# A change to a kernel

A Trainium2 kernel in raw Bass. Each change is traced through the code before it is run; then its result is given, and at the end why.

## The inputs

From the reference program:

~~~python
kernel_name = 'mk_gnn_resnorm_d2_gnn_r32_d3fb3a'
~~~

The reference program's inputs, by name, type and shape:

~~~text
x: float32 [3125, 128]
src: int32 [103125]
dst: int32 [103125]
edge_attr_64: float32 [103125, 64]
edge_weight: float32 [103125]
L1_gnn_W_node: float32 [128, 128]
L1_gnn_W_edge: float32 [128, 64]
L1_gnn_a: float32 [4, 96]
~~~

## The kernel

This version passes the check below. Parts that the changes do not touch are left out, as marked.

~~~python
from contextlib import ExitStack
import numpy as np
import concourse.bass as bass
from concourse import mybir
F32, BF16, F16, I32, I16 = (mybir.dt.float32, mybir.dt.bfloat16, mybir.dt.float16, mybir.dt.int32, mybir.dt.int16)
ALU, ACT = mybir.AluOpType, mybir.ActivationFunctionType
AX = mybir.AxisListType
P = 128
N, D, E, DE = 3125, 128, 103125, 64
H, HD = 4, 32
NB = -(-N // P)
NL = N - (NB - 1) * P
NP = NB * P
RS = 112
SH = 31
HE = SH * P
NH = -(-E // HE)
NG = NH // 2
SG = 2 * SH
NT = NH * SH
LP, LU = divmod(E - (NH - 1) * HE, SH)
RW = -(-E // P)
RF, RL = divmod(E, RW)
LAYERS = 3
GW = D + 2 * H
MW = D + H + 1
TBL = NP + 2 * P
EPS = 1e-5
BANK = 512
BPB = BANK // P
U = 64
HP = U // 2
W1, WR = 375, 275
assert W1 * WR == E and RF == P - 1 and RL >= U
HIP = NB + 1
REC = 6
NCH = -(-NB // 4)
PC = 5
NPC = NB // PC
RING = 6
UNITS = [(k, u, min(2, SH - u)) for k in range(2) for u in range(0, SH, 2)]
CHUNKS = [UNITS[i:i + BPB] for i in range(0, len(UNITS), BPB)]
NC = len(CHUNKS)
NE = NG * NC
EPRE = 3 * NC
EPB = 4
ER = 4
DR = 5
RR = 3
LB = 4
SETS = U // 4
UP = float(2 ** 14)
FAR = -float(2 ** 127)
GONE = 3.0e38
TPG = 5
SPH = -(-SH // TPG)
TG = -(-SH // 4)
CUT = (0, 12, 24, 25)
assert NE - EPRE == EPB * 20 and NPC * PC == NB
def build(nc, x, src, dst, edge_attr, edge_weight, w_node, w_edge, att, out):
    ctx = ExitStack()
    def dram(name, shape, dt):
        return nc.dram_tensor(name, shape, dt, kind="Internal").ap()
    rec_d = dram("rec_d", (P * RW + U, REC), BF16)
    adj = dram("adj", (NB, P, HIP * P), F32)
    lh_d = dram("lh_d", (NB, P, 2 * U * 2), BF16)
# ... lines 67 to 70 left out
    with ctx:
        def sb(name, shape, dt, c=ctx):
            return c.enter_context(nc.sbuf_tensor(name, shape, dt))
        ident, ones = sb("ident", [P, P], F32), sb("ones", [P, P], F32)
        iota_lo, iota_hi = sb("iota_lo", [P, P], BF16), sb("iota_hi", [P, HIP], BF16)
        Jb, J16 = sb("Jb", [P, U], BF16), sb("J16", [P, U], F16)
# ... lines 77 to 92 left out
        with ExitStack() as early:
# ... lines 94 to 106 left out
                nrow, rowf = sb("nrow", [P, NB], F32, c), sb("rowf", [P, NB], F32, c)
                cnt, offf = sb("cnt", [P, NB], F32, c), sb("offf", [P, NB], F32, c)
                rowi = sb("rowi", [P, NB], I32, c)
                drow = sb("drow", [P, DR, W1], I32, c)
            with ExitStack() as c:
                L = [sb(f"L{i}", [P, HP, P], BF16, c) for i in range(LB)]
                Hw = [sb(f"Hw{i}", [P, 3, HP, 2, HIP], BF16, c) for i in range(2)]
                Hh = sb("Hh", [P, 2, HP, HIP], BF16, c)
                recs = sb("recs", [P, RR, U, REC], BF16, c)
                Z = sb("Z", [P, 2, 5, P], BF16, c)
                dup = sb("dup", [P, 3, 5, U, 2], BF16, c)
                rows = [sb(f"rows{i}", [P, 8, BPB, P], F32, c) for i in range(2)]
        with ExitStack() as c:
            pieces = sb("pieces", [P, RING, PC, BANK], F32, c)
            yT, x1T = sb("yT", [P, 2, BANK], F32, c), sb("x1T", [P, 2, BANK], F32, c)
            xb = sb("xb", [P, NB, D], F32, c)
            src_t = sb("src_t", [P, NT], I32, c)
# ... lines 124 to 141 left out
            g_m, g_e = sb("g_m", [P, NB, H], F32, c), sb("g_e", [P, NB, H], F32, c)
            g_num = sb("g_num", [P, NB, MW], F32, c)
        mid.close()
        with ExitStack() as c:
            Att = [sb(f"Att{i}", [P, H * NB, P], F32, c) for i in range(2)]
            Lq = [sb(f"Lq{i}", [P, HP, P], F16, c) for i in range(2)]
            Hq = sb("Hq", [P, 2, HP, HIP], F16, c)
            Hx = [sb(f"Hx{i}", [P, 2, HP, H, HIP], F16, c) for i in range(2)]
            lhd = sb("lhd", [P, 3, 2, U, 2], BF16, c)
            zr = sb("zr", [P, 3, U, H], F32, c)
            am = sb("am", [P, 2, H, U], F32, c)
            am2, ex = sb("am2", [P, 2, H, U], F32, c), sb("ex", [P, 2, H, U], F32, c)
            Z16 = sb("Z16", [P, 2, 2, H, P], F16, c)
            wdup = sb("wdup", [P, 2, 2 * H, U, 2], F16, c)
            mx, sm = sb("mx", [P, 2, H], F32, c), sb("sm", [P, 3, H], F32, c)
            fm, fe = sb("fm", [P, 2, 2, H], F32, c), sb("fe", [P, 2, 2, H], F32, c)
            miss = sb("miss", [P, NB], F32, c)
            scale = sb("scale", [P, NB, H], F32, c)
            oT, on = sb("oT", [P, P], F32, c), sb("on", [P, D], F32, c)
        bank = [ctx.enter_context(nc.psum_tensor(f"bank{i}", [P, BANK], F32)) for i in range(8)]
# ... lines 162 to 171 left out
        s = {n: ctx.enter_context(nc.semaphore(n)) for n in names}
# ... lines 173 to 175 left out
        ANY_LAYERS = [("spmm", g_x[l], g_x[l + 1], 2) for l in range(LAYERS)]
        ANY_ATT = [("max", g_h, g_max, 3), ("sum", g_h, g_sum, 3)]
        passes = ANY_LAYERS + ANY_ATT
        def edge_tiles(eng, tiles, edges, signal):
            full = NH - 1
            split = lambda a: a.rearrange("p (h u) -> p h u", u=SH)
            eng.dma_start(split(tiles)[:, 0:full, :],
                          edges[0:full * HE].rearrange("(h p u) -> p h u", p=P, u=SH)).then_inc(signal, 16)
            last = edges[full * HE:E]
            eng.dma_start(tiles[0:LP, full * SH:NT], last[0:LP * SH].rearrange("(p u) -> p u", u=SH)).then_inc(signal, 16)
            eng.dma_start(tiles[LP:LP + 1, full * SH:full * SH + LU],
                          last[LP * SH:LP * SH + LU].rearrange("(o u) -> o u", o=1)).then_inc(signal, 16)
        def blocks_of(c):
            return range(4 * c, min(NB, 4 * c + 4))
        block = ctx.enter_context(nc.Block())
        @block.sync
        def _(sp):
            sp.wait_ge(s["clears"], 4)
            firsts = dst[0:E].rearrange("(r w) -> r w", w=W1)[:, 0:1]
            for k in range(3):
                r0, r1 = k * P, min(WR, (k + 1) * P)
                sp.dma_start(fcol[0:r1 - r0, k:k + 1], firsts[r0:r1, :], allow_slow_non_contiguous=True).then_inc(s["ld_f"], 16)
            def load_rows(a, t, n):
                sp.dma_start(a[0:RS, 0:RW], e_rows(t)[0:RS, :]).then_inc(s[n], 16)
                sp.dma_start(a[RS:RF, 0:RW], e_rows(t)[RS:RF, :]).then_inc(s[n], 16)
                sp.dma_start(a[RF:RF + 1, 0:RL], e_rest(t)).then_inc(s[n], 16)
# ... lines 202 to 207 left out
            for h in range(H):
                sp.dma_start(acat[h * HD:(h + 1) * HD, :, h], att[h, :].rearrange("(k d) -> d k", k=3),
                             allow_slow_non_contiguous=True).then_inc(s["ld_wt"], 16)
            sp.dma_start(wn[:, :], w_node).then_inc(s["ld_wt"], 16)
            for k in range(2):
                sp.dma_start(we2[:, k, :], w_edge).then_inc(s["ld_wt"], 16)
            def load_attr(g):
                buf, last = g % 2, g == NG - 1
                view = edge_attr[g * (SG * P):g * (SG * P) + (HE if last else SG * P), :]\
                    .rearrange("(k p u) d -> k p (u d)", p=P, u=SH)
                for k in range(1 if last else 2):
                    sp.dma_start(ea[:, buf, k, :, :].rearrange("p u d -> p (u d)"), view[k]).then_inc(s[f"ea{buf}"], 16)
                if last:
                    rest = edge_attr[(NH - 1) * HE:E, :]
                    sp.dma_start(ea[0:LP, buf, 1, :, :].rearrange("p u d -> p (u d)"),
                                 rest[0:LP * SH, :].rearrange("(p u) d -> p (u d)", u=SH)).then_inc(s[f"ea{buf}"], 16)
                    sp.dma_start(ea[LP:LP + 1, buf, 1, 0:LU, :].rearrange("p u d -> p (u d)"),
                                 rest[LP * SH:LP * SH + LU, :].rearrange("(o u) d -> o (u d)", o=1)).then_inc(s[f"ea{buf}"], 16)
# ... lines 226 to 235 left out
                .then_inc(s["rec_out"], 16)
            for g in range(2, EPRE // NC + 2):
                sp.wait_ge(s["eaT_ps"], (g - 1) * NC)
                load_attr(g)
            def store_dup(j):
                sp.wait_ge(s["dup_sb"], j + 1)
                sp.dma_start(lh_d[j, :, :], dup[:, j % 3, 0:2, :, :].rearrange("p q u k -> p (q u k)")).then_inc(s[f"dup{j % 3}"], 16)
            def adjacency():
                store_dup(0)
                store_dup(1)
                for j in range(NB):
                    if j + 2 < NB:
                        store_dup(j + 2)
                    g = (j + 9) // 2
                    if j % 2 == 1 and EPRE // NC + 2 <= g < NG:
                        sp.wait_ge(s["eaT_ps"], (g - 1) * NC)
                        load_attr(g)
                    sp.wait_ge(s["oct_sb"], 8 * (j + 1))
                    for c in range(2):
                        for d in range(2):
                            r0 = c * U + d * HIP
                            d0 = d * U + c * HP
                            sp.dma_start(adj[j, d0:d0 + HP, :].rearrange("d (i n) -> i d n", n=P),
                                         rows[j % 2][r0:r0 + HIP, :, :, :].rearrange("i o v n -> i (o v) n")).then_inc(s[f"adj{j % 2}"], 16)
            def load_piece(n):
                c, q = n // NPC % NCH, n % NPC
                if n >= RING:
                    sp.wait_ge(s["pc_used"], n - RING + 1)
                w = len(blocks_of(c)) * P
                sp.dma_start(pieces[:, n % RING, :, 0:w], adj[q * PC:(q + 1) * PC, :, c * BANK:c * BANK + w].rearrange("j p n -> p j n"))\
                    .then_inc(s[f"pc{n % RING}"], 16)
            def load_half(h):
                b = h % 4
                if h >= 4:
                    sp.wait_ge(s["p4_ps"], (h - 3) * SPH)
                sp.dma_start(lob[:, b, :], slp[0, h * SH:(h + 1) * SH, :].rearrange("(o t) e -> o (t e)", o=1)
                             .broadcast_to([P, HE])).then_inc(s[f"bc{b}"], 16)
                for v in range(4):
                    n = len(range(v, SH, 4))
                    sp.dma_start(hib[32 * v:32 * v + 32, b, 0:n, :], slp[1, h * SH + v:h * SH + v + 4 * n - 3:4, :]
                                 .rearrange("(o t) e -> o t e", o=1).broadcast_to([32, n, P])).then_inc(s[f"bh{b}"], 16)
            def layers():
                sp.wait_ge(s["elog_sb"], NG)
                sp.wait_ge(s["adj0"], 64 * (NB - NB // 2))
                sp.wait_ge(s["adj1"], 64 * (NB // 2))
                for k in range(3):
                    sp.wait_ge(s[f"dup{k}"], 16 * len(range(k, NB, 3)))
                for n in range(RING):
                    load_piece(n)
# ... lines 285 to 300 left out
            def store_half(h):
                sp.wait_ge(s["z_ready"], h + 1)
                a = elog[:, h * SH:(h + 1) * SH, :]
                n = P if h < NH - 1 else LP
                sp.dma_start(z_d[h * HE:h * HE + n * SH, :].rearrange("(p u) f -> p (u f)", u=SH),
                             a[0:n, :, :].rearrange("p u f -> p (u f)")).then_inc(s["z_out"], 16)
                if h == NH - 1:
                    sp.dma_start(z_d[E - LU:E, :].rearrange("(o u) f -> o (u f)", o=1),
                                 a[LP:LP + 1, 0:LU, :].rearrange("p u f -> p (u f)")).then_inc(s["z_out"], 16)
            def scores():
                sp.wait_ge(s["z_pad"], 1)
                sp.dma_start(z_d[E:E + U, :].rearrange("(o u) f -> o (u f)", o=1),
                             sel[0:1, 0:2, :, :].rearrange("p k u h -> p (k u h)")[:, 0:U * 2].rearrange("p (o n) -> p o n", o=1)
                             .broadcast_to([1, 2, U * 2])).then_inc(s["pad_out"], 16)
                for h in range(NH):
                    if h + 3 < NH:
                        load_half(h + 3)
                    store_half(h)
            def attention():
                for j in range(NB):
                    if j >= 3:
                        sp.wait_ge(s["hx_ready"], 2 * (j - 2))
                    else:
                        sp.wait_ge(s["z_out"], 16 * (NH + 1))
                    sp.dma_start(lhd[:, j % 3, :, :, :].rearrange("p q u k -> p (q u k)"), lh_d[j, :, :]).then_inc(s[f"lhd{j % 3}"], 16)
                for k in range(3):
                    b0, b1 = CUT[k], CUT[k + 1]
# ... lines 328 to 333 left out
            def any_path():
# ... lines 335 to 343 left out
                for t in g_x + [g_h, g_max, g_sum]:
                    w = t.shape[1]
                    sp.dma_start(t.rearrange("(p r) w -> p r w", p=P), g_zero[:, 0:w].rearrange("p (o w) -> p o w", o=1)
                                 .broadcast_to([P, TBL // P, w])).then_inc(s["g_zeroed"], 16)
                sp.wait_ge(s["g_zeroed"], 16 * (LAYERS + 4))
                sp.wait_ge(s["ld_x"], 48)
# ... lines 350 to 373 left out
        def _(pool):
# ... lines 375 to 393 left out
            pool.iota(iota_lo[:, :], pattern=[[1, P]], base=0, channel_multiplier=0,
                      allow_small_or_imprecise_dtypes=True).then_inc(c, 1)
            pool.iota(iota_hi[:, :], pattern=[[1, HIP]], base=0, channel_multiplier=0,
                      allow_small_or_imprecise_dtypes=True).then_inc(c, 1)
            turned = Jb[:, :].rearrange("p (o c v) -> p o c v", c=2, v=BPB)
            steps = [[-BPB, 8], [-HP, 2], [-1, BPB]]
# ... lines 400 to 407 left out
            pool.wait_ge(c, 14)
            pool.tensor_copy(J16[:, :], Jb[:, :]).then_inc(c, 1)
            for base, sign in ((0, 1), (31, -1)):
                pool.wait_ge(s["lane_set"], 1 + (sign < 0))
# ... lines 412 to 420 left out
            def adjacency():
                pool.wait_ge(s["off_ready"], 1)
                pool.wait_ge(s["rec_out"], 32)
                for j in range(NB):
                    if j >= RR:
                        pool.wait_ge(s["z_dve"], j - RR + 1)
                        pool.wait_ge(s["z_act"], j - RR + 1)
                    pool.indirect_dma_start(out=recs[:, j % RR, :, :].rearrange("p u f -> p (u f)"), out_offset=None, in_=rec_d,
                                            in_offset=bass.IndirectOffsetOnAxis(ap=off[:, j:j + 1], axis=0))\
                        .then_inc(s[f"recs{j % RR}"], 16)
            def attention():
                pool.wait_ge(s["z_out"], 16 * (NH + 1))
                for j in range(NB):
                    if j >= 3:
                        pool.wait_ge(s["s1_sb"], j - 2)
                    pool.indirect_dma_start(out=zr[:, j % 3, :, :].rearrange("p u f -> p (u f)"), out_offset=None, in_=z_d,
                                            in_offset=bass.IndirectOffsetOnAxis(ap=off[:, j:j + 1], axis=0))\
                        .then_inc(s[f"zr{j % 3}"], 16)
            def any_tiles(k):
                kind, table, result, gathers = passes[k]
                n0 = k * NT
                with pool.Fori(0, NT) as t:
                    pool.wait_ge(s["g_keys"], t + (n0 + 1))
                    pool.sem_inc(s["g_armed"], 1)
                    def gather(rows, t_, col, w):
                        pool.indirect_dma_start(out=rows[:, 0:w], out_offset=None, in_=t_,
                                                in_offset=bass.IndirectOffsetOnAxis(ap=g_ki[:, col:col + 1], axis=0))\
                            .then_inc(s[f"g_in{k}"], 16)
# ... lines 449 to 456 left out
                    pool.indirect_dma_start(out=result, out_offset=bass.IndirectOffsetOnAxis(ap=g_so[:, 0:1], axis=0),
                                            in_=g_new[:, 0:result.shape[1]], in_offset=None).then_inc(s["g_out"], 16)
                    pool.wait_ge(s["g_out"], t * 16 + (n0 + 1) * 16)
                    pool.sem_inc(s["g_done"], 1)
            def any_path():
# ... lines 462 to 470 left out
                pool.iota(g_trash[:, :], pattern=[[0, 1]], base=NP + P, channel_multiplier=1,
                          allow_small_or_imprecise_dtypes=True).then_inc(g, 1)
                pool.wait_ge(g, 6)
                pool.affine_select(out=g_low[:, :], in_=g_low[:, :], compare_op=ALU.is_ge, fill=0.0, base=-1,
# ... lines 475 to 490 left out
        def _(pe):
# ... lines 492 to 495 left out
            pe.matmul(bank[2][:, 0:H], we2[:, :, :].rearrange("p k d -> p (k d)"), acat[:, 2, :],
                      start=True, stop=True).then_inc(s["wt_ps"], 1)
            pe.wait_ge(s["diag_ready"], 1)
            pe.matmul(bank[3][:, 0:3 * P], ones[:, :], diag[:, :, :].rearrange("p k n -> p (k n)"), start=True, stop=True)\
                .then_inc(s["fb_ps"], 1)
            pe.wait_ge(s["bad_sb"], 1)
            pe.matmul(bank[4][:, 0:1], ones[:, :], bad[:, 2:3], start=True, stop=True).then_inc(s["bad_ps"], 1)
            pe.wait_ge(s["wt_sb"], 1)
            def logits(q):
                if q < NE:
                    g, ci = divmod(q, NC)
                    if ci == 0:
                        pe.wait_ge(s[f"ea{g % 2}"], (g // 2 + 1) * 32 + (16 if g == NG - 1 else 0))
                    if q >= 2:
                        pe.wait_ge(s["eaT_sb"], q - 1)
# ... lines 511 to 526 left out
            def turn_records(j):
                pe.wait_ge(s["z_dve"], j + 1)
                pe.wait_ge(s["z_act"], j + 1)
                if j >= 1:
                    pe.wait_ge(s["dup_sb"], j)
                else:
                    pe.wait_ge(s["wt_sb"], 1)
                for q in range(5):
                    m = pe.matmul(bank[2][:, q * U:(q + 1) * U], Z[:, j % 2, q, :], Jb[:, :], start=True, stop=True)
                m.then_inc(s["j_ps"], 1)
            def octet(n, o):
                m = 4 * n + o
                if o == 0:
                    pe.wait_ge(s["lh_ready"], n + 1)
                if m >= 2:
                    pe.wait_ge(s["oct_sb"], m - 1)
                for i in range(8):
                    c, v = i % 2, i // 2
                    pp = o * 8 + c * BPB + v
                    for k in range(3):
                        mm = pe.matmul(bank[m % 2][c * U:c * U + 2 * HIP, v * P:(v + 1) * P],
                                       Hw[n % 2][:, k, pp, :, :].rearrange("p d i -> p (d i)"), L[n % LB][:, pp, :],
                                       start=(k == 0), stop=(k == 2), tile_position=(0, c * U))
                mm.then_inc(s["oct_ps"], 1)
            def adjacency():
                turn_records(0)
                turn_records(1)
                q = EPRE
                for j in range(NB):
                    for hf in range(2):
                        n = 2 * j + hf
                        octet(n, 0)
                        if q < NE + 2:
                            logits(q)
                            q += 1
                        octet(n, 1)
                        if q < NE + 2:
                            logits(q)
                            q += 1
                        octet(n, 2)
                        octet(n, 3)
                        if hf == 0 and j + 2 < NB:
                            turn_records(j + 2)
            def chunk_turned(l, c):
                n = l * NCH + c
                pe.wait_ge(s["yT_sb"], n + 1)
                if 2 <= n < 2 * NCH + 2:
                    pe.wait_ge(s["xb_sb"], n - 1)
                elif n >= 2:
                    pe.wait_ge(s["y3_sb"], n - 2 * NCH - 1)
                for k, b in enumerate(blocks_of(c)):
                    m = pe.transpose(bank[2 + n % 2][:, k * P:(k + 1) * P], yT[:, n % 2, k * P:(k + 1) * P], ident[:, :])
                m.then_inc(s["yt_ps"], 1)
            def x1_turned(c):
                pe.wait_ge(s["x1_ready"], c + 1)
                if c >= 1:
                    pe.wait_ge(s["x1T_sb"], c)
                for k, b in enumerate(blocks_of(c)):
                    m = pe.transpose(bank[4][:, k * P:(k + 1) * P], xs[:, b, :], ident[:, :])
                m.then_inc(s["x1T_ps"], 1)
            def node_products(c):
                pe.wait_ge(s["x1T_sb"], c + 1)
                if c >= 1:
                    pe.wait_ge(s["h_sb"], c)
                for k, b in enumerate(blocks_of(c)):
                    m = pe.matmul(bank[5 + k // 2][:, k % 2 * GW:(k % 2 + 1) * GW], x1T[:, c % 2, k * P:(k + 1) * P], wext[:, :],
                                  start=True, stop=True)
                m.then_inc(s["h_ps"], 1)
# ... lines 595 to 628 left out
            def turn_sources():
                pe.wait_ge(s["lohi_sb"], 1)
                for k in range(2):
                    for q in range(7):
                        n = k * 7 + q
                        r = min(P, NT - q * P)
                        if n >= 4:
                            pe.wait_ge(s["slt_sb"], n - 3)
                        pe.transpose(bank[4 + n % 4][0:r, 0:P], lohi_f[:, k, q * P:q * P + r], ident[:, :]).then_inc(s["lohi_ps"], 1)
# ... lines 638 to 655 left out
            def turn_weights(j):
                pe.wait_ge(s["zhi_sb"], j + 1)
                pe.wait_ge(s["zlo_sb"], j + 1)
                if j >= 1:
                    pe.wait_ge(s["wdup_sb"], j)
                if j >= 3:
                    pe.wait_ge(s["fin_sb"], j - 2)
                for q in range(2 * H):
                    m = pe.matmul(bank[6][:, q * U:(q + 1) * U], Z16[:, j % 2, q // H, q % H, :], J16[:, :], start=True, stop=True)
                m.then_inc(s["q_ps"], 1)
            def weights_set(j, q):
                n, i = 2 * j + q // 8, 16 * j + q
                if q % 8 == 0:
                    pe.wait_ge(s["hx_ready"], n + 1)
                if i >= 3:
                    pe.wait_ge(s["set_sb"], i - 2)
                for v in range(4):
                    pp = q % 8 * 4 + v
                    for k in range(2):
                        for d in range(2):
                            rows = slice(d * U, (d + 1) * U)
                            m = pe.matmul(bank[i % 3 * 2 + d][:, v * H * NB:(v + 1) * H * NB].rearrange("p (h i) -> p h i", h=H),
                                          Lq[n % 2][rows, pp, :], Hx[n % 2][rows, k, pp, :, 0:NB], start=(k == 0), stop=(k == 1))
                m.then_inc(s["set_ps"], 1)
            def product(j, lo, hi):
                if lo == 0:
                    pe.wait_ge(s["set_sb"], 16 * (j + 1))
                    if j >= 1:
                        pe.wait_ge(s["oT_sb"], j)
                for i in range(lo, hi):
                    for h in range(H):
                        m = pe.matmul(bank[7][h * HD:(h + 1) * HD, 0:P], xa[:, i, h * HD:(h + 1) * HD], Att[j % 2][:, h * NB + i, :],
                                      start=(i == 0), stop=(i == NB - 1), tile_position=(0, h * HD))
                if hi == NB:
                    m.then_inc(s["pr_ps"], 1)
            def turn_result(j):
                pe.wait_ge(s["oT_sb"], j + 1)
                pe.wait_ge(s["wdup_sb"], min(NB, j + 3))
                if j >= 1:
                    pe.wait_ge(s["fin_sb"], j)
                pe.transpose(bank[6][:, 0:P], oT[:, :], ident[:, :]).then_inc(s["t_ps"], 1)
            def attention():
                pe.wait_ge(s["p4_sb"], NH * SPH)
                turn_weights(0)
                for j in range(NB + 2):
                    for q in range(SETS):
                        if j < NB:
                            weights_set(j, q)
                        if 1 <= j <= NB:
                            product(j - 1, q * NB // SETS, (q + 1) * NB // SETS)
                        if q == 2 and j >= 2:
                            turn_result(j - 2)
                        if q == 8 and j + 1 < NB:
                            turn_weights(j + 1)
            def any_tiles(k):
                kind = passes[k][0]
                w = {"spmm": D, "max": H * P, "sum": MW}[kind]
                n0 = k * NT
                with pe.Fori(0, NT) as t:
                    pe.wait_ge(s["g_keys"], t + (n0 + 1))
                    pe.matmul(bank[0][:, 0:P], ones[:, :], g_diag[:, 0, :], start=True, stop=True).then_inc(s["g_bc"], 1)
                    pe.wait_ge(s["g_msgs"], t + (n0 + 1))
                    if kind == "max":
# ... lines 719 to 722 left out
            def any_path():
# ... lines 724 to 728 left out
                for b in range(NB):
# ... lines 730 to 733 left out
                    if b:
                        pe.wait_ge(s["g_hs"], b)
                    pe.matmul(bank[3][:, 0:GW], g_x1T[:, :], wext[:, :], start=True, stop=True).then_inc(s["g_h"], 1)
                for k in range(LAYERS, len(passes)):
                    any_tiles(k)
# ... lines 739 to 748 left out
        def _(act):
# ... lines 750 to 758 left out
            act.wait_ge(s["ld_w"], 48)
            act.copy(rec[:, :, 2], w_r[:, :]).then_inc(s["wp1"], 1)
            act.wait_ge(s["fb_ps"], 1)
            act.copy(fbs[:, :], bank[3][:, 0:WR]).then_inc(s["fb_sb"], 1)
            act.wait_ge(s["wr1"], 1)
            act.copy(rec[:, :, 3], wt[:, 0, :]).then_inc(s["wp2"], 1)
            act.wait_ge(s["wr2"], 1)
            act.copy(rec[:, :, 4], wt[:, 1, :]).then_inc(s["wp3"], 1)
            def logits(q):
                if q < NE:
# ... lines 769 to 784 left out
            def split_records(j):
                act.wait_ge(s[f"recs{j % RR}"], 16 * (j // RR + 1))
                act.wait_ge(s["clean"], 1)
                if j >= 2:
                    act.wait_ge(s["j_ps"], j - 1)
                for d in range(2):
                    rows = slice(d * U, (d + 1) * U)
                    m = act.copy(Z[rows, j % 2, 0:2, d * U:(d + 1) * U], recs[rows, j % RR, :, 0:2].rearrange("p u f -> p f u"))
                m.then_inc(s["z_act"], 1)
            def duplicate(j):
                act.wait_ge(s["j_ps"], j + 1)
                if j >= 3:
                    act.wait_ge(s["lh_ready"], 2 * (j - 2))
                    act.wait_ge(s[f"dup{j % 3}"], 16 * (j // 3))
                act.copy(dup[:, j % 3, :, :, :].rearrange("p q u k -> p (q u) k"),
                         bank[2][:, 0:5 * U].rearrange("p (n o) -> p n o", o=1).broadcast_to([P, 5 * U, 2])).then_inc(s["dup_sb"], 1)
            def octet(n, o):
                j, hf = divmod(n, 2)
                m = 4 * n + o
                if hf == 0 and o == 0 and j >= 2:
                    act.wait_ge(s[f"adj{j % 2}"], 64 * (j // 2))
                act.wait_ge(s["oct_ps"], m + 1)
                act.copy(rows[j % 2][0:U + 2 * HIP, hf * 4 + o, :, :].rearrange("p v n -> p (v n)"), bank[m % 2][0:U + 2 * HIP, :])\
                    .then_inc(s["oct_sb"], 1)
            def adjacency():
                split_records(0)
                split_records(1)
                duplicate(0)
                duplicate(1)
                q = EPRE
                for j in range(NB):
                    if j + 2 < NB:
                        split_records(j + 2)
                    for hf in range(2):
                        n = 2 * j + hf
                        octet(n, 0)
                        if q < NE + 2:
                            logits(q)
                            q += 1
                        octet(n, 1)
                        if q < NE + 2:
                            logits(q)
                            q += 1
                        octet(n, 2)
                        octet(n, 3)
                        if hf == 0 and j + 2 < NB:
                            duplicate(j + 2)
            def chunk_evacuated(n):
                w = len(blocks_of(n % NCH)) * P
                act.wait_ge(s["pc_used"], (n + 1) * NPC)
                if n == 0:
                    act.wait_ge(s["adj0"], 64 * (NB - NB // 2))
                    act.wait_ge(s["adj1"], 64 * (NB // 2))
                if n >= 2:
                    act.wait_ge(s["yt_ps"], n - 1)
                act.copy(yT[:, n % 2, 0:w], bank[n % 2][:, 0:w]).then_inc(s["yT_sb"], 1)
            def sources_turned():
                for n in range(14):
                    k, q = divmod(n, 7)
                    r = min(P, NT - q * P)
                    act.wait_ge(s["lohi_ps"], n + 1)
                    act.copy(slt[0:r, k, q, :], bank[4 + n % 4][0:r, 0:P]).then_inc(s["slt_sb"], 1)
            def squares_of(c):
                act.wait_ge(s["less_ready"], c + 1)
                for b in blocks_of(c):
                    m = act.activation(junk[:, :], xs[:, b, :], ACT.Square, bias=st[:, 0, b:b + 1], accum_out=st[:, 1, b:b + 1])
                    act.drain()
                act.sem_inc(s["squares"], 1)
                bs = blocks_of(c)
                act.wait_ge(s["var_ready"], c + 1)
                act.activation(st[:, 2, bs[0]:bs[-1] + 1], st[:, 1, bs[0]:bs[-1] + 1], ACT.Sqrt).then_inc(s["std_ready"], 1)
            def x1_turned(c):
                w = len(blocks_of(c)) * P
                act.wait_ge(s["x1T_ps"], c + 1)
                if c >= 2:
                    act.wait_ge(s["h_ps"], c - 1)
                act.copy(x1T[:, c % 2, 0:w], bank[4][:, 0:w]).then_inc(s["x1T_sb"], 1)
            def nodes_out(c):
                act.wait_ge(s["h_ps"], c + 1)
                if c >= 2:
                    act.wait_ge(s["part_ready"], c - 1)
                bs = blocks_of(c)
                for k in range(0, len(bs), 2):
                    n = min(2, len(bs) - k)
                    hp = bank[5 + k // 2][:, 0:n * GW].rearrange("p (b n) -> p b n", b=n)
                    act.copy(xa[:, bs[k]:bs[k] + n, :], hp[:, :, 0:D])
                    m = act.copy(sc8[:, c % 2, k:k + n, :], hp[:, :, D:GW])
                m.then_inc(s["h_sb"], 1)
# ... lines 873 to 889 left out
            def exps(j):
                act.wait_ge(s["s1_sb"], j + 1)
                if j >= 2:
                    act.wait_ge(s["q_ps"], j - 1)
                    act.wait_ge(s["zlo_sb"], j - 1)
                    act.wait_ge(s["scale_sb"], j - 1)
                act.activation(ex[:, j % 2, :, :], am2[:, j % 2, :, :], ACT.Exp)
                act.activation(fe[:, j % 2, :, :], fm[:, j % 2, :, :], ACT.Exp).then_inc(s["e_sb"], 1)
                act.drain()
                for d in range(2):
                    rows = slice(d * U, (d + 1) * U)
                    m = act.activation(Z16[rows, j % 2, 0, :, d * U:(d + 1) * U], ex[rows, j % 2, :, :], ACT.Copy, scale=UP)
                m.then_inc(s["zhi_sb"], 1)
            def duplicate_weights(j):
                act.wait_ge(s["q_ps"], j + 1)
                if j >= 2:
                    act.wait_ge(s["hx_ready"], 2 * (j - 1))
                act.copy(wdup[:, j % 2, :, :, :].rearrange("p q u k -> p (q u) k"),
                         bank[6][:, :].rearrange("p (n o) -> p n o", o=1).broadcast_to([P, BANK, 2])).then_inc(s["wdup_sb"], 1)
            def weights_set(j, q):
                i = 16 * j + q
                if q == 0 and j >= 2:
                    act.wait_ge(s["pr_ps"], j - 1)
                act.wait_ge(s["set_ps"], i + 1)
                p0 = q % 2 * HP + q // 2 * BPB
                o = Att[j % 2][:, :, :].rearrange("p i (d q) -> p d i q", d=2)[:, :, :, p0:p0 + BPB]
                for d in range(2):
                    m = act.copy(o[:, d, :, :], bank[i % 3 * 2 + d][:, 0:4 * H * NB].rearrange("p (q i) -> p i q", q=4))
                m.then_inc(s["set_sb"], 1)
            def result_evacuated(j):
                act.wait_ge(s["pr_ps"], j + 1)
                if j >= 1:
                    act.wait_ge(s["t_ps"], j)
                act.copy(oT[:, :], bank[7][:, 0:P]).then_inc(s["oT_sb"], 1)
            def last_norm(k):
                act.wait_ge(s["less_ready"], NCH + k + 1)
                for b in range(CUT[k], CUT[k + 1]):
                    act.activation(junk[:, :], xs[:, b, :], ACT.Square, bias=st[:, 0, b:b + 1], accum_out=st[:, 1, b:b + 1])
                    act.drain()
                act.sem_inc(s["squares"], 1)
                act.wait_ge(s["var_ready"], NCH + k + 1)
                act.activation(st[:, 2, CUT[k]:CUT[k + 1]], st[:, 1, CUT[k]:CUT[k + 1]], ACT.Sqrt).then_inc(s["std_ready"], 1)
            def attention():
                act.wait_ge(s["z_out"], 16 * (NH + 1))
                act.wait_ge(s["clean"], 2)
                exps(0)
                exps(1)
                duplicate_weights(0)
                for j in range(NB + 2):
                    for q in range(SETS):
                        if j < NB:
                            weights_set(j, q)
                        if q == 0 and j >= 2:
                            result_evacuated(j - 2)
                        if q == 3 and j + 2 < NB:
                            exps(j + 2)
                        if q == 9 and j + 1 < NB:
                            duplicate_weights(j + 1)
                    for k in range(3):
                        if j == CUT[k + 1] + 1:
                            last_norm(k)
            def any_path():
# ... lines 952 to 955 left out
                for b in range(NB):
                    act.wait_ge(s["g_T"], b + 1)
                    if b:
                        act.wait_ge(s["g_h"], b)
                    act.copy(g_x1T[:, :], bank[2][:, 0:P]).then_inc(s["g_Ts"], 1)
                    act.wait_ge(s["g_h"], b + 1)
                    act.copy(hx[:, b, :], bank[3][:, 0:GW]).then_inc(s["g_hs"], 1)
                with act.Fori(0, NT) as t:
                    act.wait_ge(s["g_arg"], t + 1)
# ... lines 965 to 978 left out
        def _(dve):
# ... lines 980 to 1033 left out
                    m = dve.scalar_tensor_tensor(out=Z[rows, j % 2, 2:5, d * U:(d + 1) * U],
                                                 in0=ids[rows, :].rearrange("p (o u) -> p o u", o=1).broadcast_to([U, 3, U]),
                                                 scalar=dnode[rows, j:j + 1], in1=r[rows, :, 2:5].rearrange("p u f -> p f u"),
                                                 op0=ALU.is_equal, op1=ALU.mult)
                m.then_inc(s["z_dve"], 1)
            pair_lo = iota_lo[:, :].rearrange("p (o n k) -> p o n k", o=1, k=2).broadcast_to([P, HP, P // 2, 2])
            pair_hi = iota_hi[:, :].rearrange("p (o n k) -> p o n k", o=1, k=2).broadcast_to([P, HP, HIP // 2, 2])
            def spread(a, n):
                return a.rearrange("p u (o k) -> p u o k", o=1).broadcast_to([a.shape[0], HP, n, 2])
            def one_hots(n):
                j, hf = divmod(n, 2)
                us = slice(hf * HP, (hf + 1) * HP)
                if hf == 0:
                    dve.wait_ge(s["dup_sb"], j + 1)
                if n >= LB:
                    dve.wait_ge(s["oct_ps"], 4 * (n - LB + 1))
                dve.tensor_tensor(L[n % LB][:, :, :].rearrange("p u (n k) -> p u n k", k=2), pair_lo, spread(dup[:, j % 3, 0, us, :], P // 2),
                                  ALU.is_equal)
                dve.tensor_tensor(Hh[:, n % 2, :, :].rearrange("p u (n k) -> p u n k", k=2), pair_hi,
                                  spread(dup[:, j % 3, 1, us, :], HIP // 2), ALU.is_equal)
                dve.drain()
                if n >= 2:
                    dve.wait_ge(s["oct_ps"], 4 * (n - 1))
                for k in range(3):
                    for d in range(2):
                        rows = slice(d * U, (d + 1) * U)
                        m = dve.tensor_tensor(Hw[n % 2][rows, k, :, d, :].rearrange("p u (n k) -> p u n k", k=2),
                                              Hh[rows, n % 2, :, :].rearrange("p u (n k) -> p u n k", k=2),
                                              spread(dup[rows, j % 3, 2 + k, us, :], HIP // 2), ALU.mult)
                m.then_inc(s["lh_ready"], 1)
            def adjacency():
                dve.wait_ge(s["rec_out"], 32)
                dve.wait_ge(s["off_ready"], 1)
                for i in range(2):
                    dve.memset(Hw[i][:, :, :, :, :], 0.0)
                dve.memset(Z[:, :, :, :], 0.0)
                for i in range(2):
                    dve.memset(bank[i][:, :], 0.0)
                dve.drain()
                dve.sem_inc(s["clean"], 1)
                mask_records(0)
                mask_records(1)
                for j in range(NB):
                    if j + 2 < NB:
                        mask_records(j + 2)
                    one_hots(2 * j)
                    one_hots(2 * j + 1)
# ... lines 1081 to 1096 left out
            def lanes(h):
                dve.wait_ge(s[f"bc{h % 4}"], 16 * (h // 4 + 1))
                dve.tensor_scalar(lob[:, h % 4, :], lob[:, h % 4, :], lane[:, 0:1], None, ALU.is_equal)
                dve.wait_ge(s[f"bh{h % 4}"], 64 * (h // 4 + 1))
                dve.tensor_scalar(hib[:, h % 4, :, :], hib[:, h % 4, :, :], lane_h[:, 0:1], None, ALU.is_equal)\
                    .then_inc(s["lt_ready"], 1)
# ... lines 1103 to 1218 left out
            def weighted(n):
                j, hf = divmod(n, 2)
                us = slice(hf * HP, (hf + 1) * HP)
                if hf == 0:
                    dve.wait_ge(s[f"lhd{j % 3}"], 16 * (j // 3 + 1))
                    dve.wait_ge(s["wdup_sb"], j + 1)
                if n >= 2:
                    dve.wait_ge(s["set_ps"], 8 * (n - 1))
                dve.tensor_tensor(Lq[n % 2][:, :, :].rearrange("p u (n k) -> p u n k", k=2), pair_lo, spread(lhd[:, j % 3, 0, us, :], P // 2),
                                  ALU.is_equal)
                dve.tensor_tensor(Hq[:, n % 2, :, :].rearrange("p u (n k) -> p u n k", k=2), pair_hi,
                                  spread(lhd[:, j % 3, 1, us, :], HIP // 2), ALU.is_equal)
                dve.drain()
                for k in range(2):
                    for h in range(H):
                        m = dve.tensor_tensor(Hx[n % 2][:, k, :, h, :].rearrange("p u (n k) -> p u n k", k=2),
                                              Hq[:, n % 2, :, :].rearrange("p u (n k) -> p u n k", k=2),
                                              spread(wdup[:, j % 2, k * H + h, us, :], HIP // 2), ALU.mult)
                m.then_inc(s["hx_ready"], 1)
            def finish(j):
                dve.wait_ge(s["t_ps"], j + 1)
                dve.tensor_tensor(on[:, :].rearrange("p (h d) -> p h d", h=H), bank[6][:, 0:P].rearrange("p (h d) -> p h d", h=H),
                                  scale[:, j, :].rearrange("p (h o) -> p h o", o=1).broadcast_to([P, H, HD]), ALU.mult).then_inc(s["fin_sb"], 1)
                dve.drain()
                dve.scalar_tensor_tensor(out=xs[:, j, :], in0=on[:, :], scalar=1.0, in1=xs[:, j, :], op0=ALU.mult, op1=ALU.add,
                                         accum_out=st[:, 0, j:j + 1])
                dve.drain()
            def last_norm(k):
                b0, b1 = CUT[k], CUT[k + 1]
                less, var, std, inv = (st[:, i, b0:b1] for i in range(4))
                dve.tensor_scalar(less, less, -1.0 / D, None, ALU.mult).then_inc(s["less_ready"], 1)
                dve.wait_ge(s["squares"], NCH + k + 1)
                dve.tensor_scalar(var, var, 1.0 / D, EPS, ALU.mult, ALU.add).then_inc(s["var_ready"], 1)
                dve.wait_ge(s["std_ready"], NCH + k + 1)
                dve.reciprocal(inv, std)
                dve.drain()
                for b in range(b0, b1):
                    dve.tensor_scalar(xs[:, b, :], xs[:, b, :], st[:, 0, b:b + 1], st[:, 3, b:b + 1], ALU.add, ALU.mult)\
                        .then_inc(s["y_sb"], 1)
# ... lines 1258 to 1418 left out
INPUTS = ["x", "src", "dst", "edge_attr_64", "edge_weight", "L1_gnn_W_node", "L1_gnn_W_edge", "L1_gnn_a"]
def kernel(**inputs):
# ... lines 1421 to 1424 left out
    for name in INPUTS:
        a = np.ascontiguousarray(inputs[name])
        arrays[f"in_{name}"] = a
        args.append(nc.dram_tensor(f"in_{name}", a.shape, mybir.dt.from_np(a.dtype), kind="ExternalInput").ap())
    out = nc.dram_tensor("out", (N, D), F32, kind="ExternalOutput").ap()
# ... lines 1430 to 1433 left out
~~~

## The check

Each version is built for the chip and then run in the instruction-level simulator with its race detector on. The run must end, and the outputs must be finite and agree with the reference within bounds. A version can fail by a data race, a semaphore race, a deadlock, NaN or inf, wrong values, a read of memory that it has not written, or a refusal by the build. The simulator fills memory that was never written with NaN and refuses most reads of bytes that still belong to an earlier tile.

## Change 1, to the kernel above

~~~diff
--- before.py
+++ after.py
@@ -49,6 +49,7 @@
 RR = 3
 LB = 4
 SETS = U // 4
+LATE = 2
 UP = float(2 ** 14)
 FAR = -float(2 ** 127)
 GONE = 3.0e38
@@ -110,11 +111,11 @@
                 drow = sb("drow", [P, DR, W1], I32, c)
             with ExitStack() as c:
                 L = [sb(f"L{i}", [P, HP, P], BF16, c) for i in range(LB)]
-                Hw = [sb(f"Hw{i}", [P, 3, HP, 2, HIP], BF16, c) for i in range(2)]
-                Hh = sb("Hh", [P, 2, HP, HIP], BF16, c)
+                Hw = [sb(f"Hw{i}", [P, HP, 3, 2, HIP], BF16, c) for i in range(2)]
+                Hh = sb("Hh", [P, 2, U, HIP], BF16, c)
                 recs = sb("recs", [P, RR, U, REC], BF16, c)
                 Z = sb("Z", [P, 2, 5, P], BF16, c)
-                dup = sb("dup", [P, 3, 5, U, 2], BF16, c)
+                dup, dupw = sb("dup", [P, 3, 2, U, 2], BF16, c), sb("dupw", [P, 3, U, 3, 2], BF16, c)
                 rows = [sb(f"rows{i}", [P, 8, BPB, P], F32, c) for i in range(2)]
         with ExitStack() as c:
             pieces = sb("pieces", [P, RING, PC, BANK], F32, c)
@@ -145,14 +146,14 @@
         with ExitStack() as c:
             Att = [sb(f"Att{i}", [P, H * NB, P], F32, c) for i in range(2)]
             Lq = [sb(f"Lq{i}", [P, HP, P], F16, c) for i in range(2)]
-            Hq = sb("Hq", [P, 2, HP, HIP], F16, c)
+            Hq = sb("Hq", [P, 2, U, HIP], F16, c)
             Hx = [sb(f"Hx{i}", [P, 2, HP, H, HIP], F16, c) for i in range(2)]
             lhd = sb("lhd", [P, 3, 2, U, 2], BF16, c)
             zr = sb("zr", [P, 3, U, H], F32, c)
             am = sb("am", [P, 2, H, U], F32, c)
             am2, ex = sb("am2", [P, 2, H, U], F32, c), sb("ex", [P, 2, H, U], F32, c)
             Z16 = sb("Z16", [P, 2, 2, H, P], F16, c)
-            wdup = sb("wdup", [P, 2, 2 * H, U, 2], F16, c)
+            wdup = sb("wdup", [P, 2, 2, U, H, 2], F16, c)
             mx, sm = sb("mx", [P, 2, H], F32, c), sb("sm", [P, 3, H], F32, c)
             fm, fe = sb("fm", [P, 2, 2, H], F32, c), sb("fe", [P, 2, 2, H], F32, c)
             miss = sb("miss", [P, NB], F32, c)
@@ -239,7 +240,7 @@
                 load_attr(g)
             def store_dup(j):
                 sp.wait_ge(s["dup_sb"], j + 1)
-                sp.dma_start(lh_d[j, :, :], dup[:, j % 3, 0:2, :, :].rearrange("p q u k -> p (q u k)")).then_inc(s[f"dup{j % 3}"], 16)
+                sp.dma_start(lh_d[j, :, :], dup[:, j % 3, :, :, :].rearrange("p q u k -> p (q u k)")).then_inc(s[f"dup{j % 3}"], 16)
             def adjacency():
                 store_dup(0)
                 store_dup(1)
@@ -532,7 +533,8 @@
                 else:
                     pe.wait_ge(s["wt_sb"], 1)
                 for q in range(5):
-                    m = pe.matmul(bank[2][:, q * U:(q + 1) * U], Z[:, j % 2, q, :], Jb[:, :], start=True, stop=True)
+                    o = bank[2][:, q * U:(q + 1) * U] if q < 2 else bank[2][:, 2 * U:5 * U].rearrange("p (u k) -> p u k", k=3)[:, :, q - 2]
+                    m = pe.matmul(o, Z[:, j % 2, q, :], Jb[:, :], start=True, stop=True)
                 m.then_inc(s["j_ps"], 1)
             def octet(n, o):
                 m = 4 * n + o
@@ -545,7 +547,7 @@
                     pp = o * 8 + c * BPB + v
                     for k in range(3):
                         mm = pe.matmul(bank[m % 2][c * U:c * U + 2 * HIP, v * P:(v + 1) * P],
-                                       Hw[n % 2][:, k, pp, :, :].rearrange("p d i -> p (d i)"), L[n % LB][:, pp, :],
+                                       Hw[n % 2][:, pp, k, :, :].rearrange("p d i -> p (d i)"), L[n % LB][:, pp, :],
                                        start=(k == 0), stop=(k == 2), tile_position=(0, c * U))
                 mm.then_inc(s["oct_ps"], 1)
             def adjacency():
@@ -661,7 +663,8 @@
                 if j >= 3:
                     pe.wait_ge(s["fin_sb"], j - 2)
                 for q in range(2 * H):
-                    m = pe.matmul(bank[6][:, q * U:(q + 1) * U], Z16[:, j % 2, q // H, q % H, :], J16[:, :], start=True, stop=True)
+                    m = pe.matmul(bank[6][:, :].rearrange("p (k u h) -> p k u h", k=2, h=H)[:, q // H, :, q % H],
+                                  Z16[:, j % 2, q // H, q % H, :], J16[:, :], start=True, stop=True)
                 m.then_inc(s["q_ps"], 1)
             def weights_set(j, q):
                 n, i = 2 * j + q // 8, 16 * j + q
@@ -701,9 +704,9 @@
                     for q in range(SETS):
                         if j < NB:
                             weights_set(j, q)
-                        if 1 <= j <= NB:
-                            product(j - 1, q * NB // SETS, (q + 1) * NB // SETS)
-                        if q == 2 and j >= 2:
+                        if 1 <= j <= NB and q >= LATE:
+                            product(j - 1, (q - LATE) * NB // (SETS - LATE), (q - LATE + 1) * NB // (SETS - LATE))
+                        if q == 1 and j >= 2:
                             turn_result(j - 2)
                         if q == 8 and j + 1 < NB:
                             turn_weights(j + 1)
@@ -797,7 +800,9 @@
                     act.wait_ge(s["lh_ready"], 2 * (j - 2))
                     act.wait_ge(s[f"dup{j % 3}"], 16 * (j // 3))
                 act.copy(dup[:, j % 3, :, :, :].rearrange("p q u k -> p (q u) k"),
-                         bank[2][:, 0:5 * U].rearrange("p (n o) -> p n o", o=1).broadcast_to([P, 5 * U, 2])).then_inc(s["dup_sb"], 1)
+                         bank[2][:, 0:2 * U].rearrange("p (n o) -> p n o", o=1).broadcast_to([P, 2 * U, 2]))
+                act.copy(dupw[:, j % 3, :, :, :].rearrange("p u q k -> p (u q) k"),
+                         bank[2][:, 2 * U:5 * U].rearrange("p (n o) -> p n o", o=1).broadcast_to([P, 3 * U, 2])).then_inc(s["dup_sb"], 1)
             def octet(n, o):
                 j, hf = divmod(n, 2)
                 m = 4 * n + o
@@ -904,7 +909,7 @@
                 act.wait_ge(s["q_ps"], j + 1)
                 if j >= 2:
                     act.wait_ge(s["hx_ready"], 2 * (j - 1))
-                act.copy(wdup[:, j % 2, :, :, :].rearrange("p q u k -> p (q u) k"),
+                act.copy(wdup[:, j % 2, :, :, :, :].rearrange("p q u h k -> p (q u h) k"),
                          bank[6][:, :].rearrange("p (n o) -> p n o", o=1).broadcast_to([P, BANK, 2])).then_inc(s["wdup_sb"], 1)
             def weights_set(j, q):
                 i = 16 * j + q
@@ -937,10 +942,10 @@
                 duplicate_weights(0)
                 for j in range(NB + 2):
                     for q in range(SETS):
+                        if q == 0 and j >= 2:
+                            result_evacuated(j - 2)
                         if j < NB:
                             weights_set(j, q)
-                        if q == 0 and j >= 2:
-                            result_evacuated(j - 2)
                         if q == 3 and j + 2 < NB:
                             exps(j + 2)
                         if q == 9 and j + 1 < NB:
@@ -1037,9 +1042,13 @@
                                                  op0=ALU.is_equal, op1=ALU.mult)
                 m.then_inc(s["z_dve"], 1)
             pair_lo = iota_lo[:, :].rearrange("p (o n k) -> p o n k", o=1, k=2).broadcast_to([P, HP, P // 2, 2])
-            pair_hi = iota_hi[:, :].rearrange("p (o n k) -> p o n k", o=1, k=2).broadcast_to([P, HP, HIP // 2, 2])
+            pair_hi = iota_hi[:, :].rearrange("p (o n k) -> p o n k", o=1, k=2).broadcast_to([P, U, HIP // 2, 2])
             def spread(a, n):
-                return a.rearrange("p u (o k) -> p u o k", o=1).broadcast_to([a.shape[0], HP, n, 2])
+                return a.rearrange("p u (o k) -> p u o k", o=1).broadcast_to([a.shape[0], a.shape[1], n, 2])
+            def beside(a, n):
+                return a.rearrange("p u (o n k) -> p u o n k", o=1, k=2).broadcast_to([a.shape[0], HP, n, HIP // 2, 2])
+            def inside(a):
+                return a.rearrange("p u q (o k) -> p u q o k", o=1).broadcast_to([a.shape[0], HP, a.shape[2], HIP // 2, 2])
             def one_hots(n):
                 j, hf = divmod(n, 2)
                 us = slice(hf * HP, (hf + 1) * HP)
@@ -1049,17 +1058,16 @@
                     dve.wait_ge(s["oct_ps"], 4 * (n - LB + 1))
                 dve.tensor_tensor(L[n % LB][:, :, :].rearrange("p u (n k) -> p u n k", k=2), pair_lo, spread(dup[:, j % 3, 0, us, :], P // 2),
                                   ALU.is_equal)
-                dve.tensor_tensor(Hh[:, n % 2, :, :].rearrange("p u (n k) -> p u n k", k=2), pair_hi,
-                                  spread(dup[:, j % 3, 1, us, :], HIP // 2), ALU.is_equal)
+                if hf == 0:
+                    dve.tensor_tensor(Hh[:, j % 2, :, :].rearrange("p u (n k) -> p u n k", k=2), pair_hi, spread(dup[:, j % 3, 1, :, :], HIP // 2),
+                                      ALU.is_equal)
                 dve.drain()
                 if n >= 2:
                     dve.wait_ge(s["oct_ps"], 4 * (n - 1))
-                for k in range(3):
-                    for d in range(2):
-                        rows = slice(d * U, (d + 1) * U)
-                        m = dve.tensor_tensor(Hw[n % 2][rows, k, :, d, :].rearrange("p u (n k) -> p u n k", k=2),
-                                              Hh[rows, n % 2, :, :].rearrange("p u (n k) -> p u n k", k=2),
-                                              spread(dup[rows, j % 3, 2 + k, us, :], HIP // 2), ALU.mult)
+                for d in range(2):
+                    rows = slice(d * U, (d + 1) * U)
+                    m = dve.tensor_tensor(Hw[n % 2][rows, :, :, d, :].rearrange("p u q (n k) -> p u q n k", k=2),
+                                          beside(Hh[rows, j % 2, us, :], 3), inside(dupw[rows, j % 3, us, :, :]), ALU.mult)
                 m.then_inc(s["lh_ready"], 1)
             def adjacency():
                 dve.wait_ge(s["rec_out"], 32)
@@ -1226,14 +1234,13 @@
                     dve.wait_ge(s["set_ps"], 8 * (n - 1))
                 dve.tensor_tensor(Lq[n % 2][:, :, :].rearrange("p u (n k) -> p u n k", k=2), pair_lo, spread(lhd[:, j % 3, 0, us, :], P // 2),
                                   ALU.is_equal)
-                dve.tensor_tensor(Hq[:, n % 2, :, :].rearrange("p u (n k) -> p u n k", k=2), pair_hi,
-                                  spread(lhd[:, j % 3, 1, us, :], HIP // 2), ALU.is_equal)
+                if hf == 0:
+                    dve.tensor_tensor(Hq[:, j % 2, :, :].rearrange("p u (n k) -> p u n k", k=2), pair_hi, spread(lhd[:, j % 3, 1, :, :], HIP // 2),
+                                      ALU.is_equal)
                 dve.drain()
                 for k in range(2):
-                    for h in range(H):
-                        m = dve.tensor_tensor(Hx[n % 2][:, k, :, h, :].rearrange("p u (n k) -> p u n k", k=2),
-                                              Hq[:, n % 2, :, :].rearrange("p u (n k) -> p u n k", k=2),
-                                              spread(wdup[:, j % 2, k * H + h, us, :], HIP // 2), ALU.mult)
+                    m = dve.tensor_tensor(Hx[n % 2][:, k, :, :, :].rearrange("p u h (n k) -> p u h n k", k=2),
+                                          beside(Hq[:, j % 2, us, :], H), inside(wdup[:, j % 2, k, us, :, :]), ALU.mult)
                 m.then_inc(s["hx_ready"], 1)
             def finish(j):
                 dve.wait_ge(s["t_ps"], j + 1)
~~~

### Trace

**1. Hunks.**
- `LATE = 2`: new constant.
- `Hw` becomes [P,32,3,2,26], `Hh` [P,2,64,26]; `dup` shrinks to 2 planes; new `dupw` [P,3,64,3,2].
- `Hq` [P,2,64,26]; `wdup` [P,2,2,64,4,2], same bytes.
- `store_dup`: reads all of `dup[:, j%3]`.
- `turn_records`: q=2..4 write bank 2 columns 128..319 at stride 3.
- `octet`: `Hw` index order.
- `turn_weights`: bank 6 written at stride 4.
- PE `attention`: `product` starts at q=2, `turn_result` at q=1; banks 6, 7, `oT_sb`, `t_ps`.
- `duplicate`: two copies, `dup_sb` on the second.
- `duplicate_weights`: `wdup` view.
- ACT `attention`: `result_evacuated` ahead of `weights_set(j,0)`.
- `pair_hi`, `spread`, `beside`, `inside`.
- `one_hots`, `weighted`: `Hh`/`Hq` built once per j; merged multiplies.

**2. Space.** `Hh` and `Hq` each grow 2·32·26·2 = 3328 B. `dup`+`dupw` = 1536+2304 = 3840 B, equal to the old 3·5·64·2·2. The total cannot be formed, since allocation lines are left out. Growth also shifts later addresses, and the phase-boundary waits are partly unprinted.

**3. Strided outputs, bank 2.** Plane q−2 = k lands at column 128+3u+k, u=0..63; last 128+189+2 = 319. Does a later `start=True` spoil an earlier plane? The Trainium skill, "PSUM — Partial Sum Buffer", states that a first matmul clears written-bits, not data, and that a strided output sets bits only on its own columns; non-contiguous output costs speed. Each matmul has `start=True, stop=True`, so nothing accumulates. `duplicate` reads `bank[2][:, 2*U:5*U]` as n = 3u+k into `dupw` viewed `(u q) k`, index 3u+q. Layouts agree, and all 192 columns are written.

**4. The split copy.** Both copies sit behind `act.wait_ge(s["j_ps"], j + 1)`, so both reads follow all five matmuls. Only the `dupw` copy increments `dup_sb`. Readers of `dup` (`store_dup`, `one_hots`) and the next writer of bank 2 (`turn_records(j+1)`, `dup_sb ≥ j+1`) depend on that increment covering the first copy as well. The same page calls the ScalarE queue strict FIFO and says an increment attached to an instruction fires at its completion; it does not spell out completion order of two copies. Both are single-pass copies on one in-order queue writing disjoint tensors, so the order is likely but not stated outright. A small residual risk stays here.

**5. `dupw` reuse.** Slot j%3 is last read by `one_hots(2(j−3)+1)`, whose last instruction brings `lh_ready` to 2(j−3)+2. For j=3: readers n=0,1 give 2; the wait `lh_ready ≥ 2*(j-2)` = 2. For j=24: slot of j=21, n=43 gives 44 = 2·22. First read: `dve.wait_ge(s["dup_sb"], j + 1)` at hf=0, which also holds for hf=1 later on the queue. `store_dup` moves 2·64·2 = 256 elements, matching `lh_d` (NB,P,256).

**6. `Hh` and `Hw`.** At hf=0, `pair_hi` [P,64,13,2] meets `spread(dup[:, j%3, 1])` [P,64,13,2], written to `Hh[:, j%2]`; `dve.drain()` precedes the multiplies. At hf=1 `Hh[rows, j%2, 32:64]` was written before that same drain. The next write of slot j%2 comes at j+2, after the drains of n=2j+2 and 2j+3, so the reads of n=2j+1 are finished. Values: `Hw[p,u,k,d,i] = Hh[p,hf·32+u,i]·dupw[p,hf·32+u,k]`, as before; `octet` reads `Hw[:, pp, k]`, 52 contiguous elements. The off-diagonal d blocks stay zero from the `memset` of the whole of `Hw`. The wait `oct_ps ≥ 4*(n-1)` still precedes the write; no wait left with the removed k loop.

**7. Rank of the merged operands.** Is a partition dim plus four free dims legal? Steps in elements:
- `Hw` output: u step 156, q step 52, n step 2, k step 1; counts 32,3,13,2.
- `beside`: 26, 0, 2, 1.
- `inside(dupw)`: u step 6, q step 2 ×3, 0 ×13, 1 ×2.

Written as is, that is four free dims. The Trainium skill, "DVE: scalar operands, raw-bit mode, write accounting and state across instructions", names a tensor-tensor layout with three 3-D patterns, so four unmerged dims may not fit. Each operand collapses on its own: output (u q) merges since 156 = 3·52, and (n k) merges, leaving [52×96],[1×26]; `beside` gives [26×32],[0×3],[1×26]; `inside` gives [2×96],[0×13],[1×2]. For `weighted`: `Hx[:,k]` is contiguous; `beside(Hq,4)` gives three dims; `wdup` u step 8 = 4·2 merges to [2×128],[0×13],[1×2]. All fit three dims after merging, in the same element order. Whether the builder merges each operand separately, the Trainium skill does not say. The new `u q k` and `u h k` layouts are exactly those that make the merge possible. Both inputs start on the same `rows` partition, 0 or 64.

**8. Bank 6 layout.** Matmul q writes column (q//4)·256+4u+q%4; maximum 256+252+3 = 511, all 512 columns once. `wdup` viewed `(q u h) k` has n = q·256+4u+h. `Hx[p,k,u,h,i] = Hq·wdup[k,u,h]` equals the old `wdup[k*H+h]`. `Hq` follows step 6's drain argument; `lhd` slot reuse waits `hx_ready ≥ 2*(j-2)`, after both halves.

**9. `product` ranges.** 14 pieces: q=2 gives 0..1 (lo=0), q=3 1..3, q=9 175//14=12..200//14=14, q=15 325//14=23..25. Every piece is non-empty, lo==0 occurs only at q=2, hi==25 only at q=15, so `pr_ps` increments once per j.

**10. New order, deadlock?** PE trip j: `weights_set(j,0)`, `(j,1)`, `turn_result(j-2)`, `weights_set(j,2)`, `product(j-1,0,1)`.
- ACT trip j=2 opens with `result_evacuated(0)`: `pr_ps ≥ 1`, set at PE trip 1, q=15, which needed `set_sb` values of ACT trips 0 and 1.
- Trip 3: `result_evacuated(1)` needs `pr_ps ≥ 2` (PE trip 2) and `t_ps ≥ 1` (PE trip 2, q=1).
- `turn_result(0)`: `oT_sb ≥ 1` from ACT trip 2 start; `wdup_sb ≥ 3` from `duplicate_weights(2)`, ACT trip 1, q=9.
- `turn_result(j-2)` needs `fin_sb ≥ j−2`, from `finish(j-3)`, which needs `t_ps` of the previous trip; the DVE `attention` order is left out. The wait moves earlier by one set only.
- `product(j-1)` needs `set_sb ≥ 16j` and `oT_sb ≥ j−1`, both produced by ACT before its `weights_set(j,0)`.
- Tail: trip 25 runs `turn_result(23)` (`wdup_sb ≥ 25`) then `product(24)`; trip 26 runs `turn_result(24)` after `result_evacuated(24)`.

The printed waits form no cycle.

**11. Races in the new order.** Bank 7: `product(j-1)` overwrites after `oT_sb ≥ j−1`, the copy of result j−2. `oT` is rewritten after `t_ps ≥ j`. Bank 6: the transpose follows `wdup_sb ≥ min(NB, j+3)`; `turn_weights(j+1)` at q=8 of trip j waits `fin_sb ≥ j−1`, the `finish(j-2)` read. `Att[j%2]` is rewritten after `pr_ps ≥ j−1`. Each pair keeps its semaphore.

**12. Weighing.** No certain fault appears. Ranked by when they would be met: space (step 2), then a build refusal of the four-free-dim `tensor_tensor` operands (step 7), then the unsignalled `dup` copy (step 4). The riskiest access is the merged multiply, which fits through the merge-friendly layouts and is ordered by `dve.drain()` and `dve.wait_ge(s["dup_sb"], j + 1)`. The version is expected to pass, with refusal as the main alternative.

Verdict before the run: it passes the check (chance of passing: 70 in 100).

### Result

The version passed the check. It also gave the right result on a Trainium2 chip.

## Why change 1 passed

A near version failed with a data race:

~~~text
RaceCondition: Single-core race (core 0)
WRITE(Hh) without proper synchronization with prior op READ(Hh) which is DVE instruction #89, but this WRITE is only synchronized with DVE instructions through #88.
Prior Instruction I-26426 : DVE TensorTensor out=[dt.bfloat16@Hw1_set:[[4992, 64], [52, 96], [1, 26]]] in=[dt.bfloat16@Hh_set+832:[[1664, 64], [26, 32], [0, 3], [1, 26]], dt.bfloat16@dupw_set+192:[[1152, 64], [2, 96], [0, 13], [1, 2]]] op=AluOpType.mult 
[cut]
~~~

From that version to this one (the hunks that bear on the fault; 2 others are left out):

~~~diff
--- before.py
+++ after.py
@@ -113,5 +113,5 @@
                 L = [sb(f"L{i}", [P, HP, P], BF16, c) for i in range(LB)]
                 Hw = [sb(f"Hw{i}", [P, HP, 3, 2, HIP], BF16, c) for i in range(2)]
-                Hh = sb("Hh", [P, U, HIP], BF16, c)
+                Hh = sb("Hh", [P, 2, U, HIP], BF16, c)
                 recs = sb("recs", [P, RR, U, REC], BF16, c)
                 Z = sb("Z", [P, 2, 5, P], BF16, c)
@@ -1060,5 +1060,5 @@
                                   ALU.is_equal)
                 if hf == 0:
-                    dve.tensor_tensor(Hh[:, :, :].rearrange("p u (n k) -> p u n k", k=2), pair_hi, spread(dup[:, j % 3, 1, :, :], HIP // 2),
+                    dve.tensor_tensor(Hh[:, j % 2, :, :].rearrange("p u (n k) -> p u n k", k=2), pair_hi, spread(dup[:, j % 3, 1, :, :], HIP // 2),
                                       ALU.is_equal)
                 dve.drain()
@@ -1068,5 +1068,5 @@
                     rows = slice(d * U, (d + 1) * U)
                     m = dve.tensor_tensor(Hw[n % 2][rows, :, :, d, :].rearrange("p u q (n k) -> p u q n k", k=2),
-                                          beside(Hh[rows, us, :], 3), inside(dupw[rows, j % 3, us, :, :]), ALU.mult)
+                                          beside(Hh[rows, j % 2, us, :], 3), inside(dupw[rows, j % 3, us, :, :]), ALU.mult)
                 m.then_inc(s["lh_ready"], 1)
             def adjacency():
~~~

The most fragile place is `Hh`. It is now written once per j, at `hf == 0`, and read by the merged multiplies of both halves.

In the near version `Hh` had one slot. The multiplies of `one_hots(1)` read `Hh[rows, us, :]`, and `one_hots(2)` then rewrote all of `Hh` with no drain between, since `dve.drain()` stands after that write. Its waits do not cover the read. `dup_sb ≥ 2` does not depend on `one_hots(1)`, and the `oct_ps` wait ahead of the write needs `n >= LB`. `mask_records(3)` also stands between the two and is only partly printed; the message shows that nothing there covered the read.

The message fits this pair. The prior read has output `Hw1` (odd n) and offset 832 = 32·26 (hf=1), with row 1664 = 64·26 (one slot). `dupw+192` = 32·6 is slot 0, so likely n=1 against the write of n=2. The rule comes from the message: between two DVE instructions like these, a write must be synchronized with the earlier read.

With `Hh[:, j % 2, :, :]`, trip j+1 writes the other slot. Slot j%2 is rewritten at n=2j+4, after the drains of n=2j+2 and 2j+3. The original kernel got the same protection from `n % 2`.

`Hq` follows the same pattern in `weighted`; no run with a single-slot `Hq` alone is shown. The Trainium skill, "VectorE: DVE Perf Modes", measures the same-engine hazard for read-after-write. Harm on a chip from this write-after-read is not run.

The trace in hindsight. Step 6 decided it: the slot index `j % 2`, which puts the drains of n=2j+2 and 2j+3 ahead of the rewrite, is what the near version lacked.

Step 11 mixes two indices in two places. "`oT` is rewritten after `t_ps ≥ j`" and "`wdup_sb ≥ min(NB, j+3)`" hold only for the helper's own argument. In trip j, ACT's `result_evacuated(j-2)` waits `t_ps ≥ j−2`, and PE's `turn_result(j-2)` waits `wdup_sb ≥ min(NB, j+1)`.

Step 7 left per-operand merging open. The message prints the predicted forms, `[52, 96], [1, 26]`, `[26, 32], [0, 3], [1, 26]` and `[2, 96], [0, 13], [1, 2]`, which settles it. The build settles space (step 2). The detector accepted the unsignalled `dup` copy (step 4), and the chip result was right.

Steps 2 and 10 rested on left-out allocations and the unprinted DVE `attention` order.

To carry over. When a DVE scratch tile moves from being rebuilt every half to once per outer trip, find its last reader and its next writer on the same queue and check that a drain or semaphore lies between them. A drain placed after the write does not order that write behind the earlier reads, so the tile needs a second slot, or an earlier drain or semaphore wait.
